# Re-planned ring sizes, couple-turning and low-half split schedule for the two halves, with finer-grained waits in the MLP tower

A Trainium2 kernel in raw Bass, reviewed for correctness before it was run.

## The reference

~~~python
import numpy as np
import jax
import jax.numpy as jnp
def _softmax(x, axis=-1):
    return jax.nn.softmax(x, axis=axis)
def _gelu(x):
    return jax.nn.gelu(x, approximate=True)
def _silu(x):
    return jax.nn.silu(x)
def _sigmoid(x):
    return jax.nn.sigmoid(x)
def _layernorm(x, axis=-1, eps=1e-05):
    m = jnp.mean(x, axis=axis, keepdims=True)
    v = jnp.var(x, axis=axis, keepdims=True)
    return (x - m) / jnp.sqrt(v + eps)
def _scatter_add(tgt, idx, src, axis=0):
    return tgt.at[idx].add(src)
def _segment_sum(src, seg, n):
    return jax.ops.segment_sum(src, seg, n)
kernel_name = 'mk_dlrm_tower_d1_rec_r8_42a78f'
def setup_inputs(seed: int=0):
    np.random.seed(seed)
    _w = jnp.asarray
    def _rec_inputs():
        import jax
        import jax.numpy as jnp
        _tk = jax.random.key(seed)
        dense_ctx = jax.random.normal(jax.random.fold_in(_tk, 190), (2048, 16), jnp.float32)
        ids = jnp.stack([jax.random.randint(jax.random.fold_in(_tk, 200 + f), (2048,), 0, v, jnp.int32) for f, v in enumerate([125000, 12500, 1000, 12500, 12500, 1000, 12500, 12500, 1250, 12500, 1000, 1000, 1250, 1250, 12500, 12500, 1250, 12500, 12500, 125000, 1250, 1250, 12500, 1000, 12500, 12500, 1000, 1000, 1250, 1250, 1000, 1000, 1000, 12500, 1000, 1250, 1000, 1250, 1000, 1000])], axis=1)
        tbl_0 = 0.05 * jax.random.normal(jax.random.fold_in(_tk, 500 + 0), (125000, 64), jnp.float32)
        tbl_1 = 0.05 * jax.random.normal(jax.random.fold_in(_tk, 500 + 1), (12500, 64), jnp.float32)
        tbl_2 = 0.05 * jax.random.normal(jax.random.fold_in(_tk, 500 + 2), (1000, 64), jnp.float32)
        tbl_3 = 0.05 * jax.random.normal(jax.random.fold_in(_tk, 500 + 3), (12500, 64), jnp.float32)
        tbl_4 = 0.05 * jax.random.normal(jax.random.fold_in(_tk, 500 + 4), (12500, 64), jnp.float32)
        tbl_5 = 0.05 * jax.random.normal(jax.random.fold_in(_tk, 500 + 5), (1000, 64), jnp.float32)
        tbl_6 = 0.05 * jax.random.normal(jax.random.fold_in(_tk, 500 + 6), (12500, 64), jnp.float32)
        tbl_7 = 0.05 * jax.random.normal(jax.random.fold_in(_tk, 500 + 7), (12500, 64), jnp.float32)
        tbl_8 = 0.05 * jax.random.normal(jax.random.fold_in(_tk, 500 + 8), (1250, 64), jnp.float32)
        tbl_9 = 0.05 * jax.random.normal(jax.random.fold_in(_tk, 500 + 9), (12500, 64), jnp.float32)
        tbl_10 = 0.05 * jax.random.normal(jax.random.fold_in(_tk, 500 + 10), (1000, 64), jnp.float32)
        tbl_11 = 0.05 * jax.random.normal(jax.random.fold_in(_tk, 500 + 11), (1000, 64), jnp.float32)
        tbl_12 = 0.05 * jax.random.normal(jax.random.fold_in(_tk, 500 + 12), (1250, 64), jnp.float32)
        tbl_13 = 0.05 * jax.random.normal(jax.random.fold_in(_tk, 500 + 13), (1250, 64), jnp.float32)
        tbl_14 = 0.05 * jax.random.normal(jax.random.fold_in(_tk, 500 + 14), (12500, 64), jnp.float32)
        tbl_15 = 0.05 * jax.random.normal(jax.random.fold_in(_tk, 500 + 15), (12500, 64), jnp.float32)
        tbl_16 = 0.05 * jax.random.normal(jax.random.fold_in(_tk, 500 + 16), (1250, 64), jnp.float32)
        tbl_17 = 0.05 * jax.random.normal(jax.random.fold_in(_tk, 500 + 17), (12500, 64), jnp.float32)
        tbl_18 = 0.05 * jax.random.normal(jax.random.fold_in(_tk, 500 + 18), (12500, 64), jnp.float32)
        tbl_19 = 0.05 * jax.random.normal(jax.random.fold_in(_tk, 500 + 19), (125000, 64), jnp.float32)
        tbl_20 = 0.05 * jax.random.normal(jax.random.fold_in(_tk, 500 + 20), (1250, 64), jnp.float32)
        tbl_21 = 0.05 * jax.random.normal(jax.random.fold_in(_tk, 500 + 21), (1250, 64), jnp.float32)
        tbl_22 = 0.05 * jax.random.normal(jax.random.fold_in(_tk, 500 + 22), (12500, 64), jnp.float32)
        tbl_23 = 0.05 * jax.random.normal(jax.random.fold_in(_tk, 500 + 23), (1000, 64), jnp.float32)
        tbl_24 = 0.05 * jax.random.normal(jax.random.fold_in(_tk, 500 + 24), (12500, 64), jnp.float32)
        tbl_25 = 0.05 * jax.random.normal(jax.random.fold_in(_tk, 500 + 25), (12500, 64), jnp.float32)
        tbl_26 = 0.05 * jax.random.normal(jax.random.fold_in(_tk, 500 + 26), (1000, 64), jnp.float32)
        tbl_27 = 0.05 * jax.random.normal(jax.random.fold_in(_tk, 500 + 27), (1000, 64), jnp.float32)
        tbl_28 = 0.05 * jax.random.normal(jax.random.fold_in(_tk, 500 + 28), (1250, 64), jnp.float32)
        tbl_29 = 0.05 * jax.random.normal(jax.random.fold_in(_tk, 500 + 29), (1250, 64), jnp.float32)
        tbl_30 = 0.05 * jax.random.normal(jax.random.fold_in(_tk, 500 + 30), (1000, 64), jnp.float32)
        tbl_31 = 0.05 * jax.random.normal(jax.random.fold_in(_tk, 500 + 31), (1000, 64), jnp.float32)
        tbl_32 = 0.05 * jax.random.normal(jax.random.fold_in(_tk, 500 + 32), (1000, 64), jnp.float32)
        tbl_33 = 0.05 * jax.random.normal(jax.random.fold_in(_tk, 500 + 33), (12500, 64), jnp.float32)
        tbl_34 = 0.05 * jax.random.normal(jax.random.fold_in(_tk, 500 + 34), (1000, 64), jnp.float32)
        tbl_35 = 0.05 * jax.random.normal(jax.random.fold_in(_tk, 500 + 35), (1250, 64), jnp.float32)
        tbl_36 = 0.05 * jax.random.normal(jax.random.fold_in(_tk, 500 + 36), (1000, 64), jnp.float32)
        tbl_37 = 0.05 * jax.random.normal(jax.random.fold_in(_tk, 500 + 37), (1250, 64), jnp.float32)
        tbl_38 = 0.05 * jax.random.normal(jax.random.fold_in(_tk, 500 + 38), (1000, 64), jnp.float32)
        tbl_39 = 0.05 * jax.random.normal(jax.random.fold_in(_tk, 500 + 39), (1000, 64), jnp.float32)
        _rk = jax.random.fold_in(_tk, 7)
        W_top1 = 0.0354441 * jax.random.normal(jax.random.fold_in(_tk, 801), (796, 512), jnp.float32)
        W_top2 = 0.0441942 * jax.random.normal(jax.random.fold_in(_tk, 802), (512, 256), jnp.float32)
        W_top3 = 0.0625 * jax.random.normal(jax.random.fold_in(_tk, 803), (256, 1), jnp.float32)
        b_top1 = jnp.zeros((512,), jnp.float32)
        b_top2 = jnp.zeros((256,), jnp.float32)
        return (dense_ctx, ids, tbl_0, tbl_1, tbl_2, tbl_3, tbl_4, tbl_5, tbl_6, tbl_7, tbl_8, tbl_9, tbl_10, tbl_11, tbl_12, tbl_13, tbl_14, tbl_15, tbl_16, tbl_17, tbl_18, tbl_19, tbl_20, tbl_21, tbl_22, tbl_23, tbl_24, tbl_25, tbl_26, tbl_27, tbl_28, tbl_29, tbl_30, tbl_31, tbl_32, tbl_33, tbl_34, tbl_35, tbl_36, tbl_37, tbl_38, tbl_39, W_top1, b_top1, W_top2, b_top2, W_top3)
    dense_ctx, ids, tbl_0, tbl_1, tbl_2, tbl_3, tbl_4, tbl_5, tbl_6, tbl_7, tbl_8, tbl_9, tbl_10, tbl_11, tbl_12, tbl_13, tbl_14, tbl_15, tbl_16, tbl_17, tbl_18, tbl_19, tbl_20, tbl_21, tbl_22, tbl_23, tbl_24, tbl_25, tbl_26, tbl_27, tbl_28, tbl_29, tbl_30, tbl_31, tbl_32, tbl_33, tbl_34, tbl_35, tbl_36, tbl_37, tbl_38, tbl_39, W_top1, b_top1, W_top2, b_top2, W_top3 = _rec_inputs()
    def _L0_rec_setup():
        import jax, jax.numpy as jnp
        import numpy as np
        B, N, E = (1024, 40, 64)
        P = N * (N - 1) // 2
        def _pair_indices(n):
            row, col = ([], [])
            for i in range(n - 1):
                for j in range(i + 1, n):
                    row.append(i)
                    col.append(j)
            return (np.asarray(row), np.asarray(col))
        key = jax.random.key(seed)
        k1, k2 = jax.random.split(key)
        inputs = jax.random.normal(k1, (B, N, E), dtype=jnp.float32)
        std = float(np.sqrt(2.0 / (E + E)))
        param = jax.random.normal(k2, (E, P, E), dtype=jnp.float32) * std
        return {'inputs': inputs, 'param': param}
    _L0_rec_all = _L0_rec_setup()
    _L0_rec_in = {k: v for k, v in _L0_rec_all.items() if k in ('param',)}
    del _L0_rec_all
    return {'dense_ctx': dense_ctx, 'ids': ids, 'tbl_0': tbl_0, 'tbl_1': tbl_1, 'tbl_2': tbl_2, 'tbl_3': tbl_3, 'tbl_4': tbl_4, 'tbl_5': tbl_5, 'tbl_6': tbl_6, 'tbl_7': tbl_7, 'tbl_8': tbl_8, 'tbl_9': tbl_9, 'tbl_10': tbl_10, 'tbl_11': tbl_11, 'tbl_12': tbl_12, 'tbl_13': tbl_13, 'tbl_14': tbl_14, 'tbl_15': tbl_15, 'tbl_16': tbl_16, 'tbl_17': tbl_17, 'tbl_18': tbl_18, 'tbl_19': tbl_19, 'tbl_20': tbl_20, 'tbl_21': tbl_21, 'tbl_22': tbl_22, 'tbl_23': tbl_23, 'tbl_24': tbl_24, 'tbl_25': tbl_25, 'tbl_26': tbl_26, 'tbl_27': tbl_27, 'tbl_28': tbl_28, 'tbl_29': tbl_29, 'tbl_30': tbl_30, 'tbl_31': tbl_31, 'tbl_32': tbl_32, 'tbl_33': tbl_33, 'tbl_34': tbl_34, 'tbl_35': tbl_35, 'tbl_36': tbl_36, 'tbl_37': tbl_37, 'tbl_38': tbl_38, 'tbl_39': tbl_39, 'W_top1': W_top1, 'b_top1': b_top1, 'W_top2': W_top2, 'b_top2': b_top2, 'W_top3': W_top3, 'L0_rec_param': _L0_rec_in['param']}
def reference(dense_ctx, ids, tbl_0, tbl_1, tbl_2, tbl_3, tbl_4, tbl_5, tbl_6, tbl_7, tbl_8, tbl_9, tbl_10, tbl_11, tbl_12, tbl_13, tbl_14, tbl_15, tbl_16, tbl_17, tbl_18, tbl_19, tbl_20, tbl_21, tbl_22, tbl_23, tbl_24, tbl_25, tbl_26, tbl_27, tbl_28, tbl_29, tbl_30, tbl_31, tbl_32, tbl_33, tbl_34, tbl_35, tbl_36, tbl_37, tbl_38, tbl_39, W_top1, b_top1, W_top2, b_top2, W_top3, L0_rec_param):
    import jax
    import jax.numpy as jnp
    def _L0_rec_ref(inputs, param):
        import jax, jax.numpy as jnp
        import numpy as np
        B, N, E = (1024, 40, 64)
        P = N * (N - 1) // 2
        def _pair_indices(n):
            row, col = ([], [])
            for i in range(n - 1):
                for j in range(i + 1, n):
                    row.append(i)
                    col.append(j)
            return (np.asarray(row), np.asarray(col))
        n = inputs.shape[1]
        rowidx, colidx = _pair_indices(n)
        p = inputs[:, rowidx]
        q = inputs[:, colidx]
        out = jnp.einsum('bie,fie,bif->bi', p, param, q)
        return out[:, None, :]
    e = jnp.stack([tbl_0[ids[:, 0]], tbl_1[ids[:, 1]], tbl_2[ids[:, 2]], tbl_3[ids[:, 3]], tbl_4[ids[:, 4]], tbl_5[ids[:, 5]], tbl_6[ids[:, 6]], tbl_7[ids[:, 7]], tbl_8[ids[:, 8]], tbl_9[ids[:, 9]], tbl_10[ids[:, 10]], tbl_11[ids[:, 11]], tbl_12[ids[:, 12]], tbl_13[ids[:, 13]], tbl_14[ids[:, 14]], tbl_15[ids[:, 15]], tbl_16[ids[:, 16]], tbl_17[ids[:, 17]], tbl_18[ids[:, 18]], tbl_19[ids[:, 19]], tbl_20[ids[:, 20]], tbl_21[ids[:, 21]], tbl_22[ids[:, 22]], tbl_23[ids[:, 23]], tbl_24[ids[:, 24]], tbl_25[ids[:, 25]], tbl_26[ids[:, 26]], tbl_27[ids[:, 27]], tbl_28[ids[:, 28]], tbl_29[ids[:, 29]], tbl_30[ids[:, 30]], tbl_31[ids[:, 31]], tbl_32[ids[:, 32]], tbl_33[ids[:, 33]], tbl_34[ids[:, 34]], tbl_35[ids[:, 35]], tbl_36[ids[:, 36]], tbl_37[ids[:, 37]], tbl_38[ids[:, 38]], tbl_39[ids[:, 39]]], axis=1)
    z = _L0_rec_ref(e, L0_rec_param)
    z = z.reshape(z.shape[0], -1)
    h = jnp.concatenate([z, dense_ctx], axis=1)
    h = jnp.maximum(h @ W_top1 + b_top1, 0.0)
    h = jnp.maximum(h @ W_top2 + b_top2, 0.0)
    y = h @ W_top3
    return y
_drawn_inputs = setup_inputs
def setup_inputs(seed=0):
    import zlib
    import numpy as np
    out = dict(_drawn_inputs(seed))
    spreads = {'b_top1': (0.0, 0.1), 'b_top2': (0.0, 0.1)}
    factors = {}
    for name, (base, spread) in spreads.items():
        noise = np.random.default_rng([zlib.crc32(name.encode()), seed]).standard_normal(out[name].shape)
        drawn = base * np.exp(spread * noise) if base else spread * noise
        out[name] = jnp.asarray(drawn.astype(out[name].dtype))
    for name, factor in factors.items():
        out[name] = (out[name] * factor).astype(out[name].dtype)
    return out
~~~

## The kernel before

This version passed the check below.

~~~python
from contextlib import ExitStack
import concourse.bass as bass
from concourse import mybir
F32 = mybir.dt.float32
F32R = mybir.dt.float32r
I32 = mybir.dt.int32
ALU = mybir.AluOpType
ACT = mybir.ActivationFunctionType
P = 128
FIELDS, E = 40, 64
HALVES = 2
COUPLES = FIELDS // 2
STEPS = COUPLES
CHUNK = 512
QRING, STAGES, WRING, PRING = 6, 7, 4, 3
GATHER_LEAD = STAGES - 1
SUM_LAG = 2
W_LEAD = 2
def pair_index(i, j):
    return i * (2 * FIELDS - 1 - i) // 2 + (j - i - 1)
def plan_units():
    units = []
    for J in range(STEPS - 1):
        units += [(J, [(m, 2 * J + 1), (m, 2 * J + 2)]) for m in range(J + 1)]
    last = STEPS - 1
    units += [(last, [(m + 1, FIELDS - 1), (m, FIELDS - 1)]) for m in range(COUPLES - 2, -1, -2)]
    return units
def tower_kernel(nc, dense_ctx, ids, tables, W_top1, b_top1, W_top2, b_top2, W_top3, param, out):
    B, CTX = dense_ctx.shape
    H1, H2 = W_top1.shape[1], W_top2.shape[1]
    PAIRS = param.shape[1]
    HB = B // HALVES
    BLOCKS = HB // P
    CHUNKS = HB // CHUNK
    M1, M2 = H1 // P, H2 // P
    UNITS = plan_units()
    NU = len(UNITS)
    NT = 2 * NU
    UPG = 32
    GROUPS = -(-NU // UPG)
    first_of_step = {}
    units_of_step = {}
    for u, (J, _) in enumerate(UNITS):
        first_of_step.setdefault(J, u)
        units_of_step[J] = units_of_step.get(J, 0) + 1
    last_tile_of_q = {}
    for u, (_, tiles) in enumerate(UNITS):
        for t, (m, j) in enumerate(tiles):
            last_tile_of_q[j] = 2 * u + t
    def is_single(m, j):
        return 2 * m + 1 == j
    FIRST_COUPLES = [0, 1]
    turn_in = {first_of_step[J] + max(0, units_of_step[J] - 4): J + 2 for J in range(STEPS - 2)}
    def q_order(h, k):
        return h * (FIELDS - 1) + max(k - 1, 0)
    def q_fields(F):
        return [k for k in (2 * F, 2 * F + 1) if k]
    DVE_SPLITS = first_of_step[14]
    ctx = ExitStack()
    with ctx:
        def sb(name, shape, dt=F32):
            return ctx.enter_context(nc.sbuf_tensor(name, shape, dt))
        def psum(name, shape):
            return ctx.enter_context(nc.psum_tensor(name, shape, F32))
        def sem(name):
            return ctx.enter_context(nc.semaphore(name))
        idx = sb("idx", [P, B // P, FIELDS], I32)
        stage = sb("stage", [P, STAGES, BLOCKS, 2, E])
        pT = sb("pT", [P, COUPLES, HB])
        q = sb("q", [P, QRING, HB], F32R)
        w_raw = sb("w_raw", [P, WRING, 4 * E])
        w_split = sb("w_split", [P, WRING, 2, 4 * E], F32R)
        prod = sb("prod", [P, PRING, 2, HB])
        zs = sb("zs", [P, GROUPS, HB])
        sel = sb("sel", [P, 62])
        sel_single = sb("sel_single", [P, 62])
        ident = sb("ident", [P, P])
        ctx_rows = sb("ctx_rows", [P, B // P, 32])
        zeros = sb("zeros", [32, H1])
        b1 = sb("b1", [P, M1])
        b2 = sb("b2", [P, M2])
        w3 = sb("w3", [P, M2])
        MLP_COUPLE = 8
        y_sb = pT[0:1, 8, :]
        h2 = pT[:, 9:11, :]
        h1 = pT[:, 11:15, :]
        w2 = pT[:, 15, 0:M1 * H2].rearrange("p (k n) -> p k n", n=H2)
        w1 = pT[:, 16:20, :].rearrange("p a b -> p (a b)")[:, 0:GROUPS * H1].rearrange(
            "p (g n) -> p g n", n=H1)
        w1_rows = nc.dram_tensor("w1_rows", [GROUPS * P, H1], F32, kind="Internal").ap()
        T = [psum(f"T{i}", [P, HB]) for i in range(2)]
        turn = psum("turn", [P, HB])
        z = psum("z", [P, CHUNKS, CHUNK])
        ids_in = sem("ids_in")
        consts_in = sem("consts_in")
        consts_made = sem("consts_made")
        zeroed = sem("zeroed")
        ident_made = sem("ident_made")
        gathered = [sem(f"gathered{i}") for i in range(STAGES)]
        turned = sem("turned")
        p_ready = sem("p_ready")
        q_hi_ready = sem("q_hi_ready")
        q_lo_ready = sem("q_lo_ready")
        w_in = [sem(f"w_in{i}") for i in range(WRING)]
        w_hi_ready = sem("w_hi_ready")
        w_lo_dve = sem("w_lo_dve")
        w_lo_pool = sem("w_lo_pool")
        T_ready = sem("T_ready")
        prod_ready = sem("prod_ready")
        summed = sem("summed")
        z_out = sem("z_out")
        w1_placed = sem("w1_placed")
        tower_in = sem("tower_in")
        layer_done = sem("layer_done")
        layer_out = sem("layer_out")
        y_out = sem("y_out")
        block = ctx.enter_context(nc.Block())
        TOWER_BLOCKS = CHUNKS * (M1 + M2 + 1)
        W1_DMAS = (STEPS - 1) * STEPS // 2 + COUPLES + 1 + 4
        def wait_w_lo(eng, U):
            if U < DVE_SPLITS:
                eng.wait_ge(w_lo_dve, U + 1)
            else:
                eng.wait_ge(w_lo_pool, U - DVE_SPLITS + 1)
        w_counts = {}
        total = [0] * WRING
        for U in range(HALVES * NU):
            total[U % WRING] += 32 if UNITS[U % NU][0] < STEPS - 1 else 64
            w_counts[U] = total[U % WRING]
        def as_loaded(ap, J):
            return ap if J == STEPS - 1 else ap.rearrange("p (i j e) -> p i j e", j=2, i=2)
        def as_split(ap, J):
            return ap if J == STEPS - 1 else ap.rearrange("p (j i e) -> p i j e", j=2, i=2)
        @block.sync
        def _(sp):
            sp.dma_start(idx[:, :, :], ids.rearrange("(c p) f -> p c f", p=P)).then_inc(ids_in, 16)
            def load_weights(U):
                J, tiles = UNITS[U % NU]
                s = U % WRING
                if U >= WRING:
                    wait_w_lo(sp, U - WRING)
                for half in (0, E):
                    dst = w_raw[half:half + E, s, :]
                    if J < STEPS - 1:
                        m = tiles[0][0]
                        at, step = pair_index(2 * m, 2 * J + 1), FIELDS - 2 - 2 * m
                        src = bass.AP(param.tensor, at * E,
                                      [[PAIRS * E, E], [step * E, 2], [1, 2 * E]])
                        sp.dma_start(dst.rearrange("p (i x) -> p i x", i=2), src).then_inc(w_in[s], 16)
                    else:
                        for t, (m, j) in enumerate(tiles):
                            at, step = pair_index(2 * m, j), FIELDS - 2 - 2 * m
                            src = bass.AP(param.tensor, at * E,
                                          [[PAIRS * E, E], [step * E, 2], [1, E]])
                            sp.dma_start(dst[:, 2 * E * t:2 * E * (t + 1)].rearrange(
                                "p (i e) -> p i e", i=2), src).then_inc(w_in[s], 16)
            def place_w1(u):
                J, tiles = UNITS[u]
                g, v = divmod(u, UPG)
                s, par = divmod(v, 2)
                row = g * P + 64 * par + 2 * s
                if J < STEPS - 1:
                    m = tiles[0][0]
                    step = FIELDS - 2 - 2 * m
                    src = bass.AP(W_top1.tensor, pair_index(2 * m, 2 * J + 1) * H1,
                                  [[H1, 2], [step * H1, 2], [1, H1]])
                    dst = bass.AP(w1_rows.tensor, row * H1, [[32 * H1, 2], [H1, 2], [1, H1]])
                    sp.dma_start(dst, src).then_inc(w1_placed, 16)
                else:
                    for t, (m, j) in enumerate(tiles):
                        step = FIELDS - 2 - 2 * m
                        src = bass.AP(W_top1.tensor, pair_index(2 * m, j) * H1, [[step * H1, 2], [1, H1]])
                        sp.dma_start(w1_rows[row + 32 * t:row + 32 * t + 2, :], src).then_inc(w1_placed, 16)
            for h in range(HALVES):
                for u in range(NU):
                    load_weights(h * NU + u)
                    if h == 0:
                        place_w1(u)
                        if u == WRING:
                            base = (GROUPS - 1) * P
                            used = NU % UPG
                            sp.dma_start(w1_rows[base + used:base + used + CTX, :],
                                         W_top1[PAIRS:PAIRS + CTX, :]).then_inc(w1_placed, 16)
                            sp.wait_ge(zeroed, 1)
                            for quad in range(4):
                                a = base + 32 * quad + used + (CTX if quad == 0 else 0)
                                n = base + 32 * (quad + 1) - a
                                sp.dma_start(w1_rows[a:a + n, :], zeros[0:n, :]).then_inc(w1_placed, 16)
                if h == 0:
                    sp.wait_ge(w1_placed, 16 * W1_DMAS)
                sp.wait_ge(prod_ready, h * NT + NT - 20 + 6)
                sp.dma_start(w1, w1_rows.rearrange("(g p) n -> p g n", p=P)).then_inc(tower_in, 16)
                sp.dma_start(w2, W_top2.rearrange("(k p) n -> p k n", p=P)).then_inc(tower_in, 16)
                sp.wait_ge(layer_out, TOWER_BLOCKS * (h + 1))
                sp.dma_start(out[h * HB:(h + 1) * HB, :].rearrange("b o -> o b"), y_sb).then_inc(y_out, 16)
            sp.wait_ge(y_out, 16 * HALVES)
        @block.gpsimd
        def _(pool):
            pool.wait_ge(ids_in, 16)
            def gather(a, n):
                h, F = divmod(a, COUPLES)
                c, x = divmod(n, 2)
                if a >= STAGES and n == 0:
                    pool.wait_ge(turned, a - STAGES + 1)
                pool.indirect_dma_start(
                    out=stage[:, a % STAGES, c, x, :], out_offset=None, in_=tables[2 * F + x][:, :],
                    in_offset=bass.IndirectOffsetOnAxis(ap=idx[:, h * BLOCKS + c, 2 * F + x:2 * F + x + 1], axis=0),
                ).then_inc(gathered[a % STAGES], 16)
            def split_lo(U):
                J = UNITS[U % NU][0]
                s = U % WRING
                pool.wait_ge(w_hi_ready, U + 1)
                pool.tensor_tensor(as_split(w_split[:, s, 1, :], J), as_loaded(w_raw[:, s, :], J),
                                   as_split(w_split[:, s, 0, :], J).bitcast(F32), ALU.subtract).then_inc(w_lo_pool, 1)
            for n in range(2 * BLOCKS):
                gather(0, n)
            pool.wait_ge(ident_made, 1)
            pool.affine_select(out=ident[:, :], in_=ident[:, :], compare_op=ALU.not_equal, fill=1.0,
                               base=0, pattern=[[-1, P]], channel_multiplier=1).then_inc(ident_made, 1)
            for a in range(1, GATHER_LEAD):
                for n in range(2 * BLOCKS):
                    gather(a, n)
            for h in range(HALVES):
                if h * NU >= DVE_SPLITS:
                    for U in range(h * NU, h * NU + W_LEAD):
                        split_lo(U)
                for u, (J, _) in enumerate(UNITS):
                    a = h * COUPLES + J + GATHER_LEAD
                    n, k = units_of_step[J], u - first_of_step[J]
                    if a < HALVES * COUPLES:
                        for x in range(2 * BLOCKS * k // n, 2 * BLOCKS * (k + 1) // n):
                            gather(a, x)
                    if u + W_LEAD < NU and h * NU + u + W_LEAD >= DVE_SPLITS:
                        split_lo(h * NU + u + W_LEAD)
        @block.scalar
        def _(act):
            with nc.allow_non_contiguous_dma(reason="biases and the last layer, 1024 values"):
                act.dma_start(b1[:, :], b_top1.rearrange("(m p) -> p m", p=P)).then_inc(consts_in, 16)
                act.dma_start(b2[:, :], b_top2.rearrange("(m p) -> p m", p=P)).then_inc(consts_in, 16)
                act.dma_start(w3[:, :], W_top3.rearrange("(m p) o -> p (m o)", p=P)).then_inc(consts_in, 16)
            act.wait_ge(zeroed, 4)
            used = NU % UPG
            act.dma_start(ctx_rows[:, :, used:used + CTX],
                          dense_ctx.rearrange("(c p) x -> p c x", p=P)).then_inc(consts_in, 16)
            def split_hi(U):
                J = UNITS[U % NU][0]
                s = U % WRING
                act.wait_ge(w_in[s], w_counts[U])
                if U >= WRING:
                    act.wait_ge(T_ready, 2 * (U - WRING) + 2)
                act.copy(as_split(w_split[:, s, 0, :], J), as_loaded(w_raw[:, s, :], J)).then_inc(w_hi_ready, 1)
            def take_couple(h, F):
                act.wait_ge(turned, h * COUPLES + F + 1)
                if h and F == 0:
                    act.wait_ge(prod_ready, h * NT)
                if h and F == MLP_COUPLE:
                    act.wait_ge(y_out, 16 * h)
                act.copy(pT[:, F, :], turn[:, :]).then_inc(p_ready, 1)
                for k in q_fields(F):
                    Q, side = q_order(h, k), E * (k % 2)
                    if Q >= QRING:
                        hh, kk = divmod(Q - QRING, FIELDS - 1)
                        act.wait_ge(T_ready, hh * NT + last_tile_of_q[kk + 1] + 1)
                    act.copy(q[side:side + E, Q % QRING, :], turn[side:side + E, :]).then_inc(q_hi_ready, 1)
            def take_z(h, g):
                G = h * GROUPS + g
                act.wait_ge(summed, h * NU + min(UPG * (g + 1), NU))
                if h:
                    act.wait_ge(layer_done, TOWER_BLOCKS * h)
                act.copy(zs[:, g, 0:CHUNK], z[:, 0, :]).then_inc(z_out, 1)
                act.copy(zs[0:64, g, CHUNK:HB], z[64:P, 1, :]).then_inc(z_out, 1)
                act.copy(zs[64:P, g, CHUNK:HB], z[0:64, 1, :]).then_inc(z_out, 1)
            def tower(h):
                n = TOWER_BLOCKS * h
                def step(f):
                    nonlocal n
                    act.wait_ge(layer_done, n + 1)
                    f(turn[:, CHUNK * (n % 2):CHUNK * (n % 2 + 1)]).then_inc(layer_out, 1)
                    n += 1
                if h == 0:
                    act.wait_ge(consts_in, 64)
                for c in range(CHUNKS):
                    cols = slice(CHUNK * c, CHUNK * (c + 1))
                    for m in range(M1):
                        step(lambda t: act.activation(h1[:, m, cols], t, ACT.Relu, bias=b1[:, m:m + 1]))
                for c in range(CHUNKS):
                    cols = slice(CHUNK * c, CHUNK * (c + 1))
                    for m in range(M2):
                        step(lambda t: act.activation(h2[:, m, cols], t, ACT.Relu, bias=b2[:, m:m + 1]))
                for c in range(CHUNKS):
                    cols = slice(CHUNK * c, CHUNK * (c + 1))
                    step(lambda t: act.copy(y_sb[:, cols], t[0:1, :]))
            for h in range(HALVES):
                for U in range(h * NU, h * NU + W_LEAD):
                    split_hi(U)
                if h == 0:
                    for F in FIRST_COUPLES:
                        take_couple(h, F)
                for u in range(NU):
                    if u + W_LEAD < NU:
                        split_hi(h * NU + u + W_LEAD)
                    if u - SUM_LAG + 1 > 0 and (u - SUM_LAG + 1) % UPG == 0:
                        take_z(h, (u - SUM_LAG + 1) // UPG - 1)
                    if u in turn_in:
                        take_couple(h, turn_in[u])
                take_z(h, GROUPS - 1)
                if h + 1 < HALVES:
                    for F in FIRST_COUPLES:
                        take_couple(h + 1, F)
                tower(h)
        @block.vector
        def _(dve):
            def split_lo(U):
                J = UNITS[U % NU][0]
                s = U % WRING
                dve.wait_ge(w_hi_ready, U + 1)
                dve.tensor_tensor(as_split(w_split[:, s, 1, :], J), as_loaded(w_raw[:, s, :], J),
                                  as_split(w_split[:, s, 0, :], J).bitcast(F32), ALU.subtract).then_inc(w_lo_dve, 1)
            def q_lo(h, F):
                for k in q_fields(F):
                    Q, side, other = q_order(h, k), E * (k % 2), E * (1 - k % 2)
                    dve.wait_ge(q_hi_ready, Q + 1)
                    dve.tensor_tensor(q[other:other + E, Q % QRING, :], turn[side:side + E, :],
                                      q[side:side + E, Q % QRING, :].bitcast(F32),
                                      ALU.subtract).then_inc(q_lo_ready, 1)
            def products(h, u):
                U = h * NU + u
                for t, (m, j) in enumerate(UNITS[u][1]):
                    tile = 2 * U + t
                    dve.wait_ge(T_ready, tile + 1)
                    dve.wait_ge(p_ready, h * COUPLES + m + 1)
                    if U >= PRING:
                        dve.wait_ge(summed, U - PRING + 1)
                    dve.tensor_tensor(prod[:, U % PRING, t, :], T[t][:, :], pT[:, m, :],
                                      ALU.mult).then_inc(prod_ready, 1)
            dve.memset(ident[:, :], 0.0).then_inc(ident_made, 1)
            dve.memset(zeros[:, :], 0.0).then_inc(zeroed, 1)
            dve.memset(ctx_rows[:, :, :], 0.0).then_inc(zeroed, 1)
            dve.memset(sel[:, :], 0.0).then_inc(zeroed, 1)
            dve.memset(sel_single[:, :], 0.0).then_inc(zeroed, 1)
            dve.wait_ge(zeroed, 4)
            dve.memset(sel[0:E, 30:31], 1.0).then_inc(consts_made, 1)
            dve.memset(sel[E:P, 31:32], 1.0).then_inc(consts_made, 1)
            dve.memset(sel_single[0:E, 30:31], 1.0).then_inc(consts_made, 1)
            for h in range(HALVES):
                if h == 0:
                    for U in range(W_LEAD):
                        split_lo(U)
                    for F in FIRST_COUPLES:
                        q_lo(h, F)
                for u in range(NU):
                    products(h, u)
                    if h == 0 and u + W_LEAD < DVE_SPLITS:
                        split_lo(u + W_LEAD)
                    if u in turn_in:
                        q_lo(h, turn_in[u])
                if h + 1 < HALVES:
                    for F in FIRST_COUPLES:
                        q_lo(h + 1, F)
        @block.tensor
        def _(pe):
            def turn_free(h, F):
                pe.wait_ge(p_ready, h * COUPLES + F)
                pe.wait_ge(q_lo_ready, q_order(h, 2 * F))
            def turn_couple(h, F):
                a = h * COUPLES + F
                if a:
                    turn_free(h, F)
                if h and F == len(FIRST_COUPLES):
                    pe.wait_ge(layer_out, TOWER_BLOCKS * h)
                pe.wait_ge(gathered[a % STAGES], 16 * 2 * BLOCKS * (a // STAGES + 1))
                for c in range(BLOCKS):
                    mm = pe.transpose(turn[:, P * c:P * (c + 1)],
                                      stage[:, a % STAGES, c, :, :].rearrange("p x e -> p (x e)"), ident[:, :])
                mm.then_inc(turned, 1)
            def bilinear(h, u, t):
                U = h * NU + u
                tile = 2 * U + t
                Q = q_order(h, UNITS[u][1][t][1])
                wait_w_lo(pe, U)
                pe.wait_ge(q_lo_ready, Q + 1)
                if tile >= 2:
                    pe.wait_ge(prod_ready, tile - 1)
                for c in range(CHUNKS):
                    for part in (0, 1):
                        mm = pe.matmul(T[t][:, CHUNK * c:CHUNK * (c + 1)],
                                       w_split[:, U % WRING, part, P * t:P * (t + 1)],
                                       q[:, Q % QRING, CHUNK * c:CHUNK * (c + 1)],
                                       start=(part == 0), stop=(part == 1))
                mm.then_inc(T_ready, 1)
            def reduce(h, u):
                U = h * NU + u
                g, v = divmod(u, UPG)
                s, par = divmod(v, 2)
                in_group = min(UPG, NU - g * UPG)
                pe.wait_ge(prod_ready, 2 * U + 2)
                if v == 0 and (h or g):
                    pe.wait_ge(z_out, 3 * (h * GROUPS + g))
                for c in range(CHUNKS):
                    for t, (m, j) in enumerate(UNITS[u][1]):
                        quad = 2 * (par if c == 0 else 1 - par) + t
                        pick = sel_single if is_single(m, j) else sel
                        mm = pe.matmul(z[32 * quad:32 * quad + 32, c, :], pick[:, 30 - 2 * s:62 - 2 * s],
                                       prod[:, U % PRING, t, CHUNK * c:CHUNK * (c + 1)],
                                       start=(v < 2), stop=(v + 2 >= in_group))
                mm.then_inc(summed, 1)
            def add_ctx(h):
                if h == 0:
                    pe.wait_ge(consts_in, 64)
                for c in range(BLOCKS):
                    chunk, at = divmod(P * c, CHUNK)
                    quad = 0 if chunk == 0 else 2
                    pe.matmul(z[32 * quad:32 * quad + 32, chunk, at:at + P],
                              ctx_rows[:, h * BLOCKS + c, :], ident[:, :], start=False, stop=False)
            def tower(h):
                n = TOWER_BLOCKS * h
                pe.wait_ge(tower_in, 32 * (h + 1))
                if h + 1 < HALVES:
                    turn_free(h + 1, len(FIRST_COUPLES))
                else:
                    turn_free(h, COUPLES)
                def block_of(M, parts):
                    nonlocal n
                    if n >= TOWER_BLOCKS * h + 2:
                        pe.wait_ge(layer_out, n - 1)
                    for i, (w, x) in enumerate(parts):
                        mm = pe.matmul(turn[0:M, CHUNK * (n % 2):CHUNK * (n % 2 + 1)], w, x,
                                       start=(i == 0), stop=(i == len(parts) - 1))
                    mm.then_inc(layer_done, 1)
                    n += 1
                pe.wait_ge(z_out, 3 * GROUPS * (h + 1))
                for c in range(CHUNKS):
                    cols = slice(CHUNK * c, CHUNK * (c + 1))
                    for m in range(M1):
                        block_of(P, [(w1[:, g, P * m:P * (m + 1)], zs[:, g, cols]) for g in range(GROUPS)])
                pe.wait_ge(layer_out, TOWER_BLOCKS * h + CHUNKS * M1)
                for c in range(CHUNKS):
                    cols = slice(CHUNK * c, CHUNK * (c + 1))
                    for m in range(M2):
                        block_of(P, [(w2[:, k, P * m:P * (m + 1)], h1[:, k, cols]) for k in range(M1)])
                pe.wait_ge(layer_out, TOWER_BLOCKS * h + CHUNKS * (M1 + M2))
                for c in range(CHUNKS):
                    cols = slice(CHUNK * c, CHUNK * (c + 1))
                    block_of(1, [(w3[:, k:k + 1], h2[:, k, cols]) for k in range(M2)])
            pe.wait_ge(ident_made, 2)
            pe.wait_ge(consts_made, 3)
            for h in range(HALVES):
                if h == 0:
                    for F in FIRST_COUPLES:
                        turn_couple(h, F)
                for u in range(NU + SUM_LAG):
                    if u < NU:
                        bilinear(h, u, 0)
                    if u >= SUM_LAG:
                        reduce(h, u - SUM_LAG)
                    if u - SUM_LAG == (GROUPS - 1) * UPG + 1:
                        add_ctx(h)
                    if u in turn_in:
                        turn_couple(h, turn_in[u])
                    if u < NU:
                        bilinear(h, u, 1)
                if h + 1 < HALVES:
                    for F in FIRST_COUPLES:
                        turn_couple(h + 1, F)
                tower(h)
def kernel(**inputs):
    import numpy as np
    from concourse import bacc
    from concourse.bass_utils import run_bass_kernel_spmd
    names = (["dense_ctx", "ids"] + [f"tbl_{f}" for f in range(FIELDS)]
             + ["W_top1", "b_top1", "W_top2", "b_top2", "W_top3", "L0_rec_param"])
    nc = bacc.Bacc("TRN2", target_bir_lowering=False, num_devices=1)
    arrays, aps = {}, {}
    for name in names:
        a = np.ascontiguousarray(inputs[name])
        arrays[f"in_{name}"] = a
        aps[name] = nc.dram_tensor(f"in_{name}", a.shape, mybir.dt.from_np(a.dtype), kind="ExternalInput").ap()
    B = inputs["dense_ctx"].shape[0]
    out = nc.dram_tensor("out_y", (B, 1), F32, kind="ExternalOutput").ap()
    tower_kernel(nc, aps["dense_ctx"], aps["ids"], [aps[f"tbl_{f}"] for f in range(FIELDS)],
                 aps["W_top1"], aps["b_top1"], aps["W_top2"], aps["b_top2"], aps["W_top3"],
                 aps["L0_rec_param"], out)
    r = run_bass_kernel_spmd(nc, [arrays], core_ids=[0])
    return r.results[0]["out_y"]
~~~

## The change

The change rebalances the pipeline. It gives the q ring eight slots, takes them from the gather stages and the weight ring, and gives each half its own plan for when field couples are transposed. In the second half couples are turned one step earlier, with three couples prepared before the tower. The DVE's q_lo subtractions are spread over the units that follow a turn, and the DVE also takes the first weight splits of the second half. The tower starts each layer's chunk as soon as that chunk's inputs are out, and the ScalarE copies q before pT so that the DVE can start sooner.

~~~diff
--- before.py
+++ after.py
@@ -11,9 +11,9 @@
 HALVES = 2
 COUPLES = FIELDS // 2
 STEPS = COUPLES
 CHUNK = 512
-QRING, STAGES, WRING, PRING = 6, 7, 4, 3
+QRING, STAGES, WRING, PRING = 8, 6, 3, 3
 GATHER_LEAD = STAGES - 1
 SUM_LAG = 2
 W_LEAD = 2
 def pair_index(i, j):
@@ -48,15 +48,26 @@
         for t, (m, j) in enumerate(tiles):
             last_tile_of_q[j] = 2 * u + t
     def is_single(m, j):
         return 2 * m + 1 == j
-    FIRST_COUPLES = [0, 1]
-    turn_in = {first_of_step[J] + max(0, units_of_step[J] - 4): J + 2 for J in range(STEPS - 2)}
+    FIRST_COUPLES = [range(2), range(3)]
+    turn_in = [{}, {}]
+    for J in range(STEPS - 2):
+        n = units_of_step[J]
+        turn_in[0][first_of_step[J] + (n - 1 if J < 8 else n - 5)] = J + 2
+    for J in range(STEPS - 3):
+        turn_in[1][first_of_step[J]] = J + 3
+    q_lo_in = [{}, {}]
+    for h in range(HALVES):
+        for u, F in turn_in[h].items():
+            J, room = UNITS[u][0], first_of_step[UNITS[u][0]] + units_of_step[UNITS[u][0]] - 1
+            for x in (0, 1):
+                q_lo_in[h].setdefault(min(u + 1 + x, room + h), []).append(2 * F + x)
     def q_order(h, k):
         return h * (FIELDS - 1) + max(k - 1, 0)
     def q_fields(F):
         return [k for k in (2 * F, 2 * F + 1) if k]
-    DVE_SPLITS = first_of_step[14]
+    DVE_SPLITS = [u < first_of_step[14] for u in range(NU)] + [u < first_of_step[7] for u in range(NU)]
     ctx = ExitStack()
     with ctx:
         def sb(name, shape, dt=F32):
             return ctx.enter_context(nc.sbuf_tensor(name, shape, dt))
@@ -117,12 +128,13 @@
         block = ctx.enter_context(nc.Block())
         TOWER_BLOCKS = CHUNKS * (M1 + M2 + 1)
         W1_DMAS = (STEPS - 1) * STEPS // 2 + COUPLES + 1 + 4
         def wait_w_lo(eng, U):
-            if U < DVE_SPLITS:
-                eng.wait_ge(w_lo_dve, U + 1)
+            n = sum(DVE_SPLITS[:U + 1])
+            if DVE_SPLITS[U]:
+                eng.wait_ge(w_lo_dve, n)
             else:
-                eng.wait_ge(w_lo_pool, U - DVE_SPLITS + 1)
+                eng.wait_ge(w_lo_pool, U + 1 - n)
         w_counts = {}
         total = [0] * WRING
         for U in range(HALVES * NU):
             total[U % WRING] += 32 if UNITS[U % NU][0] < STEPS - 1 else 64
@@ -220,18 +232,15 @@
             for a in range(1, GATHER_LEAD):
                 for n in range(2 * BLOCKS):
                     gather(a, n)
             for h in range(HALVES):
-                if h * NU >= DVE_SPLITS:
-                    for U in range(h * NU, h * NU + W_LEAD):
-                        split_lo(U)
                 for u, (J, _) in enumerate(UNITS):
                     a = h * COUPLES + J + GATHER_LEAD
                     n, k = units_of_step[J], u - first_of_step[J]
                     if a < HALVES * COUPLES:
                         for x in range(2 * BLOCKS * k // n, 2 * BLOCKS * (k + 1) // n):
                             gather(a, x)
-                    if u + W_LEAD < NU and h * NU + u + W_LEAD >= DVE_SPLITS:
+                    if u + W_LEAD < NU and not DVE_SPLITS[h * NU + u + W_LEAD]:
                         split_lo(h * NU + u + W_LEAD)
         @block.scalar
         def _(act):
             with nc.allow_non_contiguous_dma(reason="biases and the last layer, 1024 values"):
@@ -250,19 +259,19 @@
                     act.wait_ge(T_ready, 2 * (U - WRING) + 2)
                 act.copy(as_split(w_split[:, s, 0, :], J), as_loaded(w_raw[:, s, :], J)).then_inc(w_hi_ready, 1)
             def take_couple(h, F):
                 act.wait_ge(turned, h * COUPLES + F + 1)
-                if h and F == 0:
-                    act.wait_ge(prod_ready, h * NT)
-                if h and F == MLP_COUPLE:
-                    act.wait_ge(y_out, 16 * h)
-                act.copy(pT[:, F, :], turn[:, :]).then_inc(p_ready, 1)
                 for k in q_fields(F):
                     Q, side = q_order(h, k), E * (k % 2)
                     if Q >= QRING:
                         hh, kk = divmod(Q - QRING, FIELDS - 1)
                         act.wait_ge(T_ready, hh * NT + last_tile_of_q[kk + 1] + 1)
                     act.copy(q[side:side + E, Q % QRING, :], turn[side:side + E, :]).then_inc(q_hi_ready, 1)
+                if h and F == 0:
+                    act.wait_ge(prod_ready, h * NT)
+                if h and F == MLP_COUPLE:
+                    act.wait_ge(y_out, 16 * h)
+                act.copy(pT[:, F, :], turn[:, :]).then_inc(p_ready, 1)
             def take_z(h, g):
                 G = h * GROUPS + g
                 act.wait_ge(summed, h * NU + min(UPG * (g + 1), NU))
                 if h:
@@ -293,20 +302,20 @@
             for h in range(HALVES):
                 for U in range(h * NU, h * NU + W_LEAD):
                     split_hi(U)
                 if h == 0:
-                    for F in FIRST_COUPLES:
+                    for F in FIRST_COUPLES[h]:
                         take_couple(h, F)
                 for u in range(NU):
                     if u + W_LEAD < NU:
                         split_hi(h * NU + u + W_LEAD)
                     if u - SUM_LAG + 1 > 0 and (u - SUM_LAG + 1) % UPG == 0:
                         take_z(h, (u - SUM_LAG + 1) // UPG - 1)
-                    if u in turn_in:
-                        take_couple(h, turn_in[u])
+                    if u in turn_in[h]:
+                        take_couple(h, turn_in[h][u])
                 take_z(h, GROUPS - 1)
                 if h + 1 < HALVES:
-                    for F in FIRST_COUPLES:
+                    for F in FIRST_COUPLES[h + 1]:
                         take_couple(h + 1, F)
                 tower(h)
         @block.vector
         def _(dve):
@@ -315,15 +324,14 @@
                 s = U % WRING
                 dve.wait_ge(w_hi_ready, U + 1)
                 dve.tensor_tensor(as_split(w_split[:, s, 1, :], J), as_loaded(w_raw[:, s, :], J),
                                   as_split(w_split[:, s, 0, :], J).bitcast(F32), ALU.subtract).then_inc(w_lo_dve, 1)
-            def q_lo(h, F):
-                for k in q_fields(F):
-                    Q, side, other = q_order(h, k), E * (k % 2), E * (1 - k % 2)
-                    dve.wait_ge(q_hi_ready, Q + 1)
-                    dve.tensor_tensor(q[other:other + E, Q % QRING, :], turn[side:side + E, :],
-                                      q[side:side + E, Q % QRING, :].bitcast(F32),
-                                      ALU.subtract).then_inc(q_lo_ready, 1)
+            def q_lo(h, k):
+                Q, side, other = q_order(h, k), E * (k % 2), E * (1 - k % 2)
+                dve.wait_ge(q_hi_ready, Q + 1)
+                dve.tensor_tensor(q[other:other + E, Q % QRING, :], turn[side:side + E, :],
+                                  q[side:side + E, Q % QRING, :].bitcast(F32),
+                                  ALU.subtract).then_inc(q_lo_ready, 1)
             def products(h, u):
                 U = h * NU + u
                 for t, (m, j) in enumerate(UNITS[u][1]):
                     tile = 2 * U + t
@@ -342,22 +350,24 @@
             dve.memset(sel[0:E, 30:31], 1.0).then_inc(consts_made, 1)
             dve.memset(sel[E:P, 31:32], 1.0).then_inc(consts_made, 1)
             dve.memset(sel_single[0:E, 30:31], 1.0).then_inc(consts_made, 1)
             for h in range(HALVES):
-                if h == 0:
-                    for U in range(W_LEAD):
-                        split_lo(U)
-                    for F in FIRST_COUPLES:
-                        q_lo(h, F)
+                for U in range(h * NU, h * NU + W_LEAD):
+                    split_lo(U)
+                if h == 0:
+                    for F in FIRST_COUPLES[h]:
+                        for k in q_fields(F):
+                            q_lo(h, k)
                 for u in range(NU):
                     products(h, u)
-                    if h == 0 and u + W_LEAD < DVE_SPLITS:
-                        split_lo(u + W_LEAD)
-                    if u in turn_in:
-                        q_lo(h, turn_in[u])
+                    if u + W_LEAD < NU and DVE_SPLITS[h * NU + u + W_LEAD]:
+                        split_lo(h * NU + u + W_LEAD)
+                    for k in q_lo_in[h].get(u, []):
+                        q_lo(h, k)
                 if h + 1 < HALVES:
-                    for F in FIRST_COUPLES:
-                        q_lo(h + 1, F)
+                    for F in FIRST_COUPLES[h + 1]:
+                        for k in q_fields(F):
+                            q_lo(h + 1, k)
         @block.tensor
         def _(pe):
             def turn_free(h, F):
                 pe.wait_ge(p_ready, h * COUPLES + F)
@@ -365,9 +375,9 @@
             def turn_couple(h, F):
                 a = h * COUPLES + F
                 if a:
                     turn_free(h, F)
-                if h and F == len(FIRST_COUPLES):
+                if h and F == len(FIRST_COUPLES[h]):
                     pe.wait_ge(layer_out, TOWER_BLOCKS * h)
                 pe.wait_ge(gathered[a % STAGES], 16 * 2 * BLOCKS * (a // STAGES + 1))
                 for c in range(BLOCKS):
                     mm = pe.transpose(turn[:, P * c:P * (c + 1)],
@@ -415,53 +425,54 @@
             def tower(h):
                 n = TOWER_BLOCKS * h
                 pe.wait_ge(tower_in, 32 * (h + 1))
                 if h + 1 < HALVES:
-                    turn_free(h + 1, len(FIRST_COUPLES))
+                    turn_free(h + 1, len(FIRST_COUPLES[h + 1]))
                 else:
                     turn_free(h, COUPLES)
                 def block_of(M, parts):
                     nonlocal n
                     if n >= TOWER_BLOCKS * h + 2:
                         pe.wait_ge(layer_out, n - 1)
                     for i, (w, x) in enumerate(parts):
+                        if n == TOWER_BLOCKS * h:
+                            pe.wait_ge(z_out, 3 * (GROUPS * h + i + 1))
                         mm = pe.matmul(turn[0:M, CHUNK * (n % 2):CHUNK * (n % 2 + 1)], w, x,
                                        start=(i == 0), stop=(i == len(parts) - 1))
                     mm.then_inc(layer_done, 1)
                     n += 1
-                pe.wait_ge(z_out, 3 * GROUPS * (h + 1))
                 for c in range(CHUNKS):
                     cols = slice(CHUNK * c, CHUNK * (c + 1))
                     for m in range(M1):
                         block_of(P, [(w1[:, g, P * m:P * (m + 1)], zs[:, g, cols]) for g in range(GROUPS)])
-                pe.wait_ge(layer_out, TOWER_BLOCKS * h + CHUNKS * M1)
-                for c in range(CHUNKS):
-                    cols = slice(CHUNK * c, CHUNK * (c + 1))
+                for c in range(CHUNKS):
+                    cols = slice(CHUNK * c, CHUNK * (c + 1))
+                    pe.wait_ge(layer_out, TOWER_BLOCKS * h + (c + 1) * M1)
                     for m in range(M2):
                         block_of(P, [(w2[:, k, P * m:P * (m + 1)], h1[:, k, cols]) for k in range(M1)])
-                pe.wait_ge(layer_out, TOWER_BLOCKS * h + CHUNKS * (M1 + M2))
-                for c in range(CHUNKS):
-                    cols = slice(CHUNK * c, CHUNK * (c + 1))
+                for c in range(CHUNKS):
+                    cols = slice(CHUNK * c, CHUNK * (c + 1))
+                    pe.wait_ge(layer_out, TOWER_BLOCKS * h + CHUNKS * M1 + (c + 1) * M2)
                     block_of(1, [(w3[:, k:k + 1], h2[:, k, cols]) for k in range(M2)])
             pe.wait_ge(ident_made, 2)
             pe.wait_ge(consts_made, 3)
             for h in range(HALVES):
                 if h == 0:
-                    for F in FIRST_COUPLES:
+                    for F in FIRST_COUPLES[h]:
                         turn_couple(h, F)
                 for u in range(NU + SUM_LAG):
                     if u < NU:
                         bilinear(h, u, 0)
                     if u >= SUM_LAG:
                         reduce(h, u - SUM_LAG)
                     if u - SUM_LAG == (GROUPS - 1) * UPG + 1:
                         add_ctx(h)
-                    if u in turn_in:
-                        turn_couple(h, turn_in[u])
+                    if u in turn_in[h]:
+                        turn_couple(h, turn_in[h][u])
                     if u < NU:
                         bilinear(h, u, 1)
                 if h + 1 < HALVES:
-                    for F in FIRST_COUPLES:
+                    for F in FIRST_COUPLES[h + 1]:
                         turn_couple(h + 1, F)
                 tower(h)
 def kernel(**inputs):
     import numpy as np
~~~

## The check

The check is the build for the chip, then a run in the instruction-level simulator with its race detector on. The run must end, and the outputs must be finite and agree with the reference within bounds. The ways it can end:

A. it passes
B. a data race: two accesses to the same memory (SBUF, PSUM or DRAM) that nothing orders, a PSUM bank conflict among them
C. a semaphore race: a wait that different increments can meet, or an increment or clear that is not ordered with a wait and can change what the wait sees
D. deadlock or hang: instructions wait on each other for ever, whether the build finds the cycle, the simulator stops, or the run times out
E. NaN or inf turns up in an output or on the way
F. wrong values: finite, but they differ from the reference by more than the check allows
G. a read of memory that was never written or still holds another tile's data, or an access out of bounds
H. the build refuses the kernel: no space, an operand or instruction that the hardware rules do not allow, or a check of the builder such as low-precision accumulation
I. the chip stops the program with an error

## The review, before the run

**SBUF space.** The tensors sum to about 209,424 bytes per partition. The Trainium skill's SBUF page gives about 208 KiB (212,992 bytes) as usable, so this fits. PSUM still uses exactly 8 banks.

**Weight ring of 3.** `split_hi(u+2)` waits for `T_ready` of unit u-1, which needs only weights already split. `load_weights` waits for w_lo of U-3. The counts in `wait_w_lo` match: the DVE does U = 0..104 and 200..227, Pool does the rest, each in U order. Safe.

**Gathers.** With six stages, gather `a` waits for `turned >= a - 5`. Those couples are turned at least two steps earlier in both halves. Safe.

**q ring of 8.** In half 1, from J = 2 on, a turn at the start of step J reuses the slots of fields 2J-2 and 2J-1. Their last tiles precede that point in PE order. The `T_ready` wait guards the overwrite.

**Tower.** Layer 2 chunk c waits for `(c+1)*M1` and layer 3 for `CHUNKS*M1 + (c+1)*M2`. Both match the order of the ScalarE steps. The per-group `z_out` waits cover every zs read in the first block, and later blocks follow in program order.

**turn, read by two engines.** The `pT` copy now follows the q_hi copies, so the ScalarE may read all of `turn` while the DVE's q_lo reads half of it. Nothing orders these two reads. The data cannot go stale, because `turn_free` waits for both. The skill's PSUM page counts concurrent reads of one bank and quadrant as a collision, so a strict bank check could object here. In the old order the concurrent reads were in different quadrants.

**turn, rewritten by PE: the least trustworthy place.** `turn_couple(h, F)` waits for `q_lo_ready >= q_order(h, 2F)`, meaning every earlier field has had its q_lo. Where the DVE performs those q_lo therefore matters.

Half 0 works. For J < 8 the turn and both q_lo fall at the last unit of the step, and the next turn is a step later. For J >= 8 the q_lo come one and two units after the turn, with the next turn well beyond.

Half 1 turns at `first_of_step[J]`, which is u = 0, 1, 3, 6 and so on.
- For u = 0, F = 3: room = 0. `min(u + 1 + x, room + h)` gives 1 for both x, so q_lo of fields 6 and 7 sits in DVE iteration u = 1.
- That iteration runs `products(h, u)` first. For t = 1, U = 201, tile = 403, so it waits for `T_ready >= 404`.
- PE at u = 1 runs `bilinear(h, u, 0)`, bringing T_ready to 403. It then runs `turn_couple(1, 4)`, and only after that `bilinear(h, u, 1)`, which would make it 404.
- `turn_couple(1, 4)` waits for `q_lo_ready >= 39 + 7 = 46`. The count so far is 39 from half 0 plus 5 for fields 1..5, which is 44. The missing two are fields 6 and 7.

PE waits for the DVE's q_lo(6) and q_lo(7). The DVE waits inside `products(1, 1)` for the PE's second tile of the same unit. No other engine increments either semaphore, so this is a cycle independent of timing.

The same shape recurs at u = 3. Field 9 has `min(3, 3) = 3`, while `turn_couple(1, 5)` at u = 3 needs count 48. From J = 3 on, the q_lo fall at least one unit before the next turn, so only the short steps are affected. The old code ran q_lo in the same DVE iteration as its turn, so the next turn never met this.

**Numerics and layout.** The arithmetic, access patterns and matmul flags are unchanged.

Chances: A 2%, B 13%, C 1%, D 80%, E 0.5%, F 1%, G 1%, H 1%, I 0.5%.

Forecast: D

## The result

The version failed with a data race.

~~~text
PsumBankConflict: PSUM bank conflict (core 0): DVE READ(turn) and the earlier Activation READ(turn) both use PSUM bank 4, partitions 64-95, and nothing orders them: the earlier instruction is Activation instruction #8 and engine DVE is only synchronized with Activation instructions through #7. Two engines may not access one 2048-byte PSUM bank within the same 32-partition quadrant at the same time, reads included and whether or not their bytes overlap (here partitions 0-127 on Activation and 64-127 on DVE): the bank is one single-ported RAM per partition and the hardware does not arbitrate. On trn2 the NEFF runs to completion and NRT reports TRAINIUM_NC_ERROR_TYPE_PSUM_COLLISION (NRT_EXEC_COMPLETED_WITH_ERR, code 1004), a colliding read can return corrupted data and a colliding Activation or DVE write is mostly dropped; measured for every pairing of a PE write, an Activation read or write and a DVE read or write in one block, clean across quadrants and across banks. Order the two with a semaphore wait, or put them on different banks. (neuron-cc's scheduler fences such pairs, in a pass concourse does not run; Tile serializes the accesses to each PSUM bank.)
Prior Instruction I-4026 : ACT TensorCopy out=[dt.float32@pT_set:[[20480, 128], [1, 1024]]] in=[dt.float32@turn_set:[[1024, 128], [1, 1024]]]  update:S[p_ready]++1
Current Instruction I-5583 : DVE TensorTensor wait:S[q_hi_ready]>=1 out=[dt.float32r@q_set:[[8192, 64], [1, 1024]]] in=[dt.float32@turn_set+65536:[[1024, 64], [1, 1024]], dt.float32@q_set+524288:[[8192, 64], [1, 1024]]] op=AluOpType.subtract  update:S[q_lo_ready]++1
~~~

## The repair

A later version passed the same check. Against the failing version:

~~~diff
--- before.py
+++ after.py
@@ -260,17 +260,17 @@
                 act.copy(as_split(w_split[:, s, 0, :], J), as_loaded(w_raw[:, s, :], J)).then_inc(w_hi_ready, 1)
             def take_couple(h, F):
                 act.wait_ge(turned, h * COUPLES + F + 1)
+                if h and F == 0:
+                    act.wait_ge(prod_ready, h * NT)
+                if h and F == MLP_COUPLE:
+                    act.wait_ge(y_out, 16 * h)
+                act.copy(pT[:, F, :], turn[:, :]).then_inc(p_ready, 1)
                 for k in q_fields(F):
                     Q, side = q_order(h, k), E * (k % 2)
                     if Q >= QRING:
                         hh, kk = divmod(Q - QRING, FIELDS - 1)
                         act.wait_ge(T_ready, hh * NT + last_tile_of_q[kk + 1] + 1)
                     act.copy(q[side:side + E, Q % QRING, :], turn[side:side + E, :]).then_inc(q_hi_ready, 1)
-                if h and F == 0:
-                    act.wait_ge(prod_ready, h * NT)
-                if h and F == MLP_COUPLE:
-                    act.wait_ge(y_out, 16 * h)
-                act.copy(pT[:, F, :], turn[:, :]).then_inc(p_ready, 1)
             def take_z(h, g):
                 G = h * GROUPS + g
                 act.wait_ge(summed, h * NU + min(UPG * (g + 1), NU))
@@ -327,8 +327,9 @@
                                   as_split(w_split[:, s, 0, :], J).bitcast(F32), ALU.subtract).then_inc(w_lo_dve, 1)
             def q_lo(h, k):
                 Q, side, other = q_order(h, k), E * (k % 2), E * (1 - k % 2)
+                dve.wait_ge(p_ready, h * COUPLES + k // 2 + 1)
                 dve.wait_ge(q_hi_ready, Q + 1)
-                dve.tensor_tensor(q[other:other + E, Q % QRING, :], turn[side:side + E, :],
+                dve.tensor_tensor(q[other:other + E, Q % QRING, :], pT[side:side + E, k // 2, :],
                                   q[side:side + E, Q % QRING, :].bitcast(F32),
                                   ALU.subtract).then_inc(q_lo_ready, 1)
             def products(h, u):
@@ -371,7 +372,7 @@
         def _(pe):
             def turn_free(h, F):
                 pe.wait_ge(p_ready, h * COUPLES + F)
-                pe.wait_ge(q_lo_ready, q_order(h, 2 * F))
+                pe.wait_ge(q_hi_ready, q_order(h, 2 * F))
             def turn_couple(h, F):
                 a = h * COUPLES + F
                 if a:
~~~

## Which parts matter

Each of these was run through the same check:

- only the part of the repair at lines 263 to 263 (from `for k in q_fields(F):`) of the failing version: failed with a data race ("RaceCondition: Single-core race (core 0) / WRITE(pT) without proper synchronization with prior op WRITE(pT) which is Activation instruction #7, but this WRITE is only synchronized with Activation instructions through #0. / Prior Instruction I-4025 : ACT TensorCopy wait:S[turned]>=1 out=[dt.float32@pT_set:[[20480, 128], [1, 1024]]] in=[dt.float32@turn_set:[[1024, 128], [1, 1024]]]  update:S[p_ready]++1")
- only the part of the repair at lines 269 to 273 (from `if h and F == 0:`) of the failing version: deadlocked ("DeadlockException: Deadlock detected! / simulate(): machine quiescent with 12 timeline(s) still parked — deadlock: /   core 0 I-1864: parked on SemWait { wait: SyncWait { sync_type: semaphore, id: 111, ant_name: Some("turned"), wait_mode: sem_ge_imm, wait_value: Some(2), wait_reg: None }, receive_overhead_ns: 8 }")
- only the part of the repair at lines 330 to 331 (from `dve.wait_ge(q_hi_ready, Q + 1)`) of the failing version: deadlocked ("DeadlockException: Deadlock detected! / simulate(): machine quiescent with 5 timeline(s) still parked — deadlock: /   core 0 I-13477: parked on SemWait { wait: SyncWait { sync_type: semaphore, id: 114, ant_name: Some("q_lo_ready"), wait_mode: sem_ge_imm, wait_value: Some(46), wait_reg: None }, receive_overhead_ns: 12 }")
- the repair without its part at lines 263 to 263 (from `for k in q_fields(F):`) of the failing version: deadlocked ("DeadlockException: Deadlock detected! / simulate(): machine quiescent with 10 timeline(s) still parked — deadlock: /   core 0 I-1864: parked on SemWait { wait: SyncWait { sync_type: semaphore, id: 111, ant_name: Some("turned"), wait_mode: sem_ge_imm, wait_value: Some(2), wait_reg: None }, receive_overhead_ns: 8 }")
- the repair without its part at lines 269 to 273 (from `if h and F == 0:`) of the failing version: failed with a data race ("RaceCondition: Single-core race (core 0) / WRITE(pT) without proper synchronization with prior op WRITE(pT) which is Activation instruction #7, but this WRITE is only synchronized with Activation instructions through #0. / Prior Instruction I-4025 : ACT TensorCopy wait:S[turned]>=1 out=[dt.float32@pT_set:[[20480, 128], [1, 1024]]] in=[dt.float32@turn_set:[[1024, 128], [1, 1024]]]  update:S[p_ready]++1")
- the repair without its part at lines 330 to 331 (from `dve.wait_ge(q_hi_ready, Q + 1)`) of the failing version: failed with a data race ("PsumBankConflict: PSUM bank conflict (core 0): PE WRITE(turn) and the earlier DVE READ(turn) both use PSUM bank 4, partitions 64-95, and nothing orders them: the earlier instruction is DVE instruction #11 and engine PE is only synchronized with DVE instructions through #8. Two engines may not access one 2048-byte PSUM bank within the same 32-partition quadrant at the same time, reads included and whether or not their bytes overlap (here partitions 64-127 on DVE and 0-127 on PE): the bank is one single-ported RAM per partition and the hardware does not ar")

## Why

**The conflict.** The changed `take_couple` puts the copy into `pT` last:

`act.copy(q[side:side + E, Q % QRING, :], turn[side:side + E, :]).then_inc(q_hi_ready, 1)`
`act.copy(pT[:, F, :], turn[:, :]).then_inc(p_ready, 1)`

`q_lo` on the DVE waits only for `dve.wait_ge(q_hi_ready, Q + 1)` and then reads `turn[side:side + E, :]`. Nothing orders that read against the `pT` copy, which reads all 128 partitions of `turn`.

The counts match couple 0 of half 0. ScalarE issues four DMAs and two `split_hi` copies. Its seventh instruction is then the q copy of field 1 and its eighth the `pT` copy. Field 1 has Q = 0, so the DVE waits for `q_hi_ready` >= 1, which covers instructions through #7 only. Its side is 64, so its read covers partitions 64-127, and the message names quadrant 64-95 of bank 4.

The old order was safe. The `pT` copy came first, so `q_hi_ready` implied that it had finished. The only possible overlap was a q_lo on partitions 0-63 with a q copy on 64-127, which are different quadrants.

**The deadlock behind it.** With only lines 330 to 331 of the repair, the conflict is gone and the run stops on `q_lo_ready` 46. Only PE waits on that semaphore. The first wait for 46 in PE order is in `turn_couple(1, 4)`, where `q_order(1, 8)` = 39 + 7.
- In PE order, that wait at u = 1 of half 1 stands after `bilinear(h, u, 0)` and before `bilinear(h, u, 1)`.
- In DVE order, q_lo of fields 6 and 7 stands after `products(1, 1)`, which waits for `T_ready` >= 404. The tile of `bilinear(1, 1, 1)` supplies that value.

PE waits for the DVE's q_lo and the DVE waits for PE's second tile. The failing version has the same order, but its race is reported at couple 0 of half 0.

**The repair.** It does three things:
- It moves the `pT` copy back in front of the q copies (263 and 269 to 273).
- It makes `q_lo` read `pT[side:side + E, k // 2, :]` after a `p_ready` wait (330 to 331). The DVE then no longer reads `turn`, so the pair in the message no longer exists.
- It makes `turn_free` wait for `q_hi_ready` instead of `q_lo_ready`. PE needs only ScalarE's reads to be over, and the wait on the DVE that closed the cycle is gone.

This cures both faults and does not merely silence the check.

The pieces depend on each other. Without 330 to 331, nothing keeps PE from rewriting `turn` while the DVE still reads it: DVE #11 is field 1's q_lo, after eight memsets and two splits. The two halves of the move belong together. One alone leaves two `pT` copies, which race, or none, so that `p_ready` never rises and ScalarE parks on `turned` 2.

**Not settled.** The whole move alone was not run. By the code it should clear the conflict and leave the deadlock. Lines 330 to 331 with the `turn_free` line but without the move were not run either. The code suggests that pair might suffice, since the DVE no longer reads `turn`. The `turn_free` line was never run alone or left out alone.

The ring sizes, weight-split plan and tower waits play no part in the reported conflict. The half-1 turn and q_lo schedule makes the deadlock.

## On a chip

The conflict can do harm: the Trainium skill's PSUM page reports that a ScalarE read and a VectorE read overlapping in one bank and quadrant raise `PSUM_COLLISION`, and that colliding reads mostly get wrong data. It needs overlap in time, which is likely because the DVE is released just as the `pT` copy comes up. The cycle in half 1 follows from the code and the partial run, and would hang a chip that got that far.

## The review in hindsight

The review named the failing pair and its cause, then chose another letter. It wrote "a strict bank check could object here" and gave B 13%.

Two facts at hand make that pair a fault under B. The check counts a PSUM bank conflict as a data race, and the PSUM page counts reads against reads, as the review itself said. The reassurance "The data cannot go stale, because `turn_free` waits for both" is right about a rewrite by PE but does not bear on two simultaneous readers. Counting ScalarE's instructions for couple 0 bears out the review's "Nothing orders these two reads": `q_hi_ready` >= 1 covers the q copy and not the copy after it.

The step not taken was to ask which fault comes first. The conflict lies at the first couple of half 0, and the deadlock at u = 1 of half 1.

The deadlock argument itself was sound. The run with only lines 330 to 331 of the repair parked on exactly the value 46 that the review derived.

## What to carry to other kernels

When an engine's reads of one PSUM tensor are reordered, recheck every semaphore that another engine uses to start reading the same tensor: an increment covers no instruction after the one that carries it. Treat two readers on different engines as a conflict when they share a bank and a 32-partition quadrant and nothing orders them. When two faults are found, place each in the order in which the run reaches it and expect the earlier one to be reported, unless the build finds the other first. When a consumer's work is moved to a later trip, check that no producer waits for it before supplying what that trip waits for.
